# A change to a kernel

A Trainium2 kernel in raw Bass. Each change is traced through the code before it is run; then its result is given, and at the end why.

## The inputs

From the reference program:

~~~python
kernel_name = 'mk_decoder_preln_d4_seqx_r8_b6c9bd'
~~~

The reference program's inputs, by name, type and shape:

~~~text
x: float32 [16, 64, 256]
ctx_512: float32 [16, 64, 64]
L0_attn_Wq: float32 [192, 256]
L0_attn_Wk: float32 [192, 256]
L0_attn_Wv: float32 [384, 256]
L0_attn_Wb: float32 [6, 256]
L0_attn_Wa: float32 [6, 256]
L0_attn_A_log: float32 [6]
L0_attn_dt_bias: float32 [6]
L0_attn_conv_wq: float32 [192, 4]
L0_attn_conv_wk: float32 [192, 4]
L0_attn_conv_wv: float32 [384, 4]
L0_attn_Wg: float32 [384, 256]
L0_attn_norm_w: float32 [64]
L0_attn_Wo: float32 [256, 384]
L0_ffn_gate_w: float32 [256, 8]
L0_ffn_fc1_w: float32 [8, 256, 256]
L0_ffn_fc1_b: float32 [8, 256]
L0_ffn_fc2_w: float32 [8, 256, 256]
L0_ffn_fc2_b: float32 [8, 256]
L0_ffn_alpha: float32 [8]
L1_attn_Wa: float32 [64, 256]
L1_attn_ba: float32 [64]
L1_attn_Wb: float32 [64, 256]
L1_attn_bb: float32 [64]
L1_attn_Wout: float32 [256, 64]
L1_attn_bout: float32 [256]
L1_xattn_Wq: float32 [2048, 256]
L1_xattn_w_kc_q: float32 [16, 128, 192]
L1_xattn_w_kc_kv: float32 [16, 128, 64]
L1_xattn_W_qr: float32 [16, 192, 64]
L1_xattn_W_kr: float32 [16, 64, 64]
L1_xattn_Wo: float32 [256, 2048]
L1_ffn_Wg: float32 [8, 256, 256]
L1_ffn_Wu: float32 [8, 256, 256]
L1_ffn_Wd: float32 [8, 256, 256]
L1_ffn_Ga: float32 [2, 256, 64]
L1_ffn_Gb: float32 [2, 64, 256]
L1_ffn_Ua: float32 [2, 256, 64]
L1_ffn_Ub: float32 [2, 64, 256]
L1_ffn_Da: float32 [2, 256, 64]
L1_ffn_Db: float32 [2, 64, 256]
L1_ffn_Wr: float32 [256, 8]
L1_ffn_temperature: float32 [1]
L2_attn_Wq: float32 [16, 256, 16]
L2_attn_bq: float32 [16, 16]
L2_attn_Wk: float32 [16, 256, 16]
L2_attn_bk: float32 [16, 16]
L2_attn_Wv: float32 [16, 256, 16]
L2_attn_bv: float32 [16, 16]
L2_attn_Wo: float32 [256, 256]
L2_attn_bo: float32 [256]
L2_xattn_Wq: float32 [2048, 256]
L2_xattn_w_kc_q: float32 [16, 128, 192]
L2_xattn_w_kc_kv: float32 [16, 128, 64]
L2_xattn_W_qr: float32 [16, 192, 64]
L2_xattn_W_kr: float32 [16, 64, 64]
L2_xattn_Wo: float32 [256, 2048]
L2_ffn_weight: float32 [256, 256]
L2_ffn_scale: float32 [256]
L2_ffn_expert_masks: float32 [32, 256, 256]
L2_ffn_router_w: float32 [32, 256]
L3_attn_Wq_a: float32 [256, 192]
L3_attn_q_norm_w: float32 [192]
L3_attn_Wq_b: float32 [192, 3072]
L3_attn_Wk_rope: float32 [256, 64]
L3_attn_Wkv_a: float32 [256, 64]
L3_attn_kv_norm_w: float32 [64]
L3_attn_Wkv_b: float32 [64, 4096]
L3_attn_Wo: float32 [2048, 256]
L3_ffn_A: float32 [8, 64, 256]
L3_ffn_Bw: float32 [8, 256, 64]
L3_ffn_Wg: float32 [8, 256]
~~~

## The kernel

This version passes the check below. Parts that the changes do not touch are left out, as marked.

~~~python
from contextlib import ExitStack, contextmanager
import concourse.bass as bass
from concourse import mybir
P = 128
BATCH, SEQ, D = 16, 64, 256
TOK = BATCH * SEQ
NT = TOK // P
KC = D // P
BANK = 512
EPS_LN = 1e-5
ALU = mybir.AluOpType
ACT = mybir.ActivationFunctionType
AX = mybir.AxisListType
F32 = mybir.dt.float32
# ... lines 15 to 20 stand in the diff
    def __init__(self, tensor, cols):
        self.tensor, self.cols, self.at = tensor, cols, 0
    def take(self, *dims, rows=P, dt=F32):
        n = 1
        for d in dims:
            n *= d
        words = (n + 1) // 2 if dt == BF16 else n
        assert self.at + words <= self.cols, (self.at, words, self.cols)
        ap = self.tensor[0:rows, self.at:self.at + words]
        self.at += words
# ... lines 31 to 37 left out
    def clear(self):
        self.at = 0
class Named:
    pass
class Kit:
    @contextmanager
    def stage(self, *names):
        nc = self.nc
        self.serial += 1
        named = {n: nc.alloc_semaphore(f"{n}_{self.serial}") for n in names}
        if self.former:
            nc.clear_and_free_semaphores(self.former)
        self.former = list(named.values())
        with nc.Block() as block:
            yield block, named
class Chain:
    def __init__(self, eng, sem):
        self.eng, self.sem, self.n = eng, sem, 0
    def step(self, ins):
        self.n += 1
        ins.then_inc(self.sem, 1)
        self.eng.wait_ge(self.sem, self.n)
# ... lines 60 to 64 left out
def bc(ap, dim, n):
    lst = [list(p) for p in ap.ap]
    lst.insert(dim, [0, n])
    return bass.AP(tensor=ap.tensor, offset=ap.offset, ap=lst)
def constants(k):
    nc = k.nc
    causal = k.h.rearrange("p j d -> p (j d)")[:, 0:NT * SEQ]
    with k.stage("zeroed", "ident", "x_in", "causal_in", "halves") as (block, s):
        @block.sync
        def _(sp):
            sp.dma_start(k.x, k.dram["x"].rearrange("b t d -> (b t) d").rearrange("(j p) d -> p j d", p=P)).then_inc(s["x_in"], 16)
            sp.dma_start(causal, k.dram["const_causal"]).then_inc(s["causal_in"], 16)
            sp.dma_start(k.rev, k.dram["const_rev"]).then_inc(s["x_in"], 16)
            sp.wait_ge(s["x_in"], 32)
        @block.vector
        def _(dve):
            dve.wait_ge(s["causal_in"], 16)
            nc.vector.tensor_copy(k.causal, causal).then_inc(s["halves"], 1)
            dve.wait_ge(s["ident"], 1)
            nc.vector.tensor_copy(k.ident16, k.ident).then_inc(s["halves"], 1)
        @block.gpsimd
        def _(pool):
            nc.gpsimd.memset(k.ident, 0.0).then_inc(s["zeroed"], 1)
            pool.wait_ge(s["zeroed"], 1)
            nc.gpsimd.affine_select(out=k.ident, in_=k.ident, compare_op=ALU.not_equal, fill=1.0, base=0,
                                    pattern=[[-1, P]], channel_multiplier=1).then_inc(s["ident"], 1)
def layernorm(k, eps=EPS_LN):
    nc, x, h, hT, ps = k.nc, k.x, k.h, k.hT, k.ps
    stats, mv, std, rstd = k.nstats, k.nmv, k.nstd, k.nrstd
    with k.stage("stats", "aggr", "veps", "std", "rstd", "normed", "turned", "hT") as (block, s):
        @block.vector
        def _(dve):
# ... lines 97 to 106 left out
            for j in range(NT):
                nc.vector.tensor_scalar(h[:, j, :], x[:, j, :], mv[:, j, 0:1], rstd[:, j:j + 1],
                                        ALU.subtract, ALU.mult).then_inc(s["normed"], 1)
        @block.tensor
        def _(pe):
            for j in range(NT):
                pe.wait_ge(s["normed"], j + 1)
                for c in range(KC):
                    at = (j % 4) * P
                    last = nc.tensor.transpose(ps[:, (j // 4) * KC + c, at:at + P], h[:, j, c * P:(c + 1) * P], k.ident)
                last.then_inc(s["turned"], 1)
        @block.scalar
        def _(act):
            act.wait_ge(s["veps"], 1)
            nc.scalar.activation(std, std, ACT.Sqrt).then_inc(s["std"], 1)
            for half in range(2):
                act.wait_ge(s["turned"], 4 * half + 4)
                for c in range(KC):
                    nc.scalar.copy(hT[:, c, half * BANK:(half + 1) * BANK], ps[:, half * KC + c, :]).then_inc(s["hT"], 1)
NORM_SEMS = ("n_stats", "n_aggr", "n_veps", "n_std", "n_rstd", "n_normed", "n_turned", "n_hT")
def norm_front(k, s, dve, i):
    nc = k.nc
    for j in (2 * i, 2 * i + 1):
        nc.vector.bn_stats(k.nstats[:, j, :], k.x[:, j, :]).then_inc(s["n_stats"], 1)
    for j in (2 * i, 2 * i + 1):
        dve.wait_ge(s["n_stats"], j + 1)
        nc.vector.bn_aggr(k.nmv[:, j, :], k.nstats[:, j, :]).then_inc(s["n_aggr"], 1)
    dve.wait_ge(s["n_aggr"], 2 * i + 2)
    nc.vector.tensor_scalar(k.nstd[:, 2 * i:2 * i + 2], k.nmv[:, 2 * i:2 * i + 2, 1], EPS_LN, None, ALU.add).then_inc(s["n_veps"], 1)
def norm_back(k, s, dve, i):
    nc = k.nc
    dve.wait_ge(s["n_std"], i + 1)
    nc.vector.reciprocal(k.nrstd[:, 2 * i:2 * i + 2], k.nstd[:, 2 * i:2 * i + 2]).then_inc(s["n_rstd"], 1)
    dve.wait_ge(s["n_rstd"], i + 1)
    for j in (2 * i, 2 * i + 1):
        nc.vector.tensor_scalar(k.h[:, j, :], k.x[:, j, :], k.nmv[:, j, 0:1], k.nrstd[:, j:j + 1],
                                ALU.subtract, ALU.mult).then_inc(s["n_normed"], 1)
# ... lines 144 to 151 left out
    for jj in range(2):
# ... lines 153 to 180 left out
    return bass.AP(tensor=ap.tensor, offset=ap.offset, ap=[[0, n]] + [list(p) for p in ap.ap])
def stage_L1_attn(k, w):
    nc, ps = k.nc, k.ps
# ... lines 184 to 187 left out
    S = 64
# ... lines 189 to 207 left out
        def _(act):
            act.wait_ge(w.sem, w.loaded)
            for g, dst in enumerate((a, b)):
                act.wait_ge(s["proj"], g + 1)
                nc.scalar.activation(dst, ps[0:S, 2 * g:2 * g + 2, :].rearrange("p a b -> p (a b)"), ACT.Tanh,
                                     bias=w.bias[:, g:g + 1]).then_inc(s["tanh"], 1)
            norm_scalar_part(k, s, act, (0, 1))
        @block.gpsimd
        def _(pool):
            pool.wait_ge(w.sem, w.loaded)
            nc.gpsimd.tensor_tensor(k.h, k.h, bc(w.bout, 1, NT), ALU.add).then_inc(s["hb"], 1)
            pool.wait_ge(s["hb"], 1)
            nc.gpsimd.tensor_tensor(k.x, k.x, k.h, ALU.add).then_inc(s["xh"], 1)
# ... lines 221 to 238 left out
GQA_KV, GQA_G, GQA_D = 8, 4, 8
# ... lines 240 to 245 left out
    for row in range(4):
# ... lines 247 to 253 left out
def stage_gqa(k, w):
    nc, ps, x = k.nc, k.ps, k.x
# ... lines 256 to 259 left out
    pr = k.work.take(2, 16, SEQ)
    pT = k.work.take(2, 8, P)
    mx = k.work.take(2, 16)
# ... lines 263 to 265 left out
    scale = float(GQA_D) ** -0.5
# ... lines 267 to 269 left out
    with k.stage("hzero", "hd", "spread", "vzero", "vones", "vals", "scored", "maxed", "centred", "expd", "turned", "copied",
                 "pv", "rsum", "normed", "added", *NORM_SEMS) as (block, s):
        @block.tensor
        def _(pe):
# ... lines 274 to 283 left out
            def turn(u):
                pe.wait_ge(s["expd"], u + 1)
                if u >= 1:
                    pe.wait_ge(s["copied"], 2 * u)
                for n in range(8):
                    last = nc.tensor.transpose(ps[:, 4 + n // 4, (n % 4) * P:(n % 4 + 1) * P],
                                               pr[:, u % 2, 2 * n:2 * n + 2, :].rearrange("p a t -> p (a t)"), k.ident)
                last.then_inc(s["turned"], 1)
# ... lines 292 to 392 left out
                nc.vector.tensor_tensor(xv, xv, ob.rearrange("p (c f) -> p c f", c=2), ALU.add).then_inc(s["added"], 1)
# ... lines 394 to 419 left out
        self.pr = room.take(3, NT, SEQ)
        self.mx = room.take(2, NT)
# ... lines 422 to 425 left out
def attend(k, block, s, t, key_rows, q_of, q_hooks, scale, causal=None, turn_banks=(2, 3)):
    nc, ps, x = k.nc, k.ps, k.x
    @block.tensor
    def _(pe):
        def scores(h):
# ... lines 431 to 437 left out
            for b in range(BATCH):
                tok, at = b * SEQ, (b // 2) * SEQ
# ... lines 440 to 444 left out
        def turn(h):
            pe.wait_ge(s["probs"], h + 1)
            gap = 1 if turn_banks[0] == turn_banks[1] else 2
            if h >= gap:
                pe.wait_ge(s["copied"], h + 1 - gap)
            for jp in range(4):
                last = nc.tensor.transpose(ps[:, turn_banks[h % 2], jp * P:(jp + 1) * P],
                                           t.pr[:, h % 3, 2 * jp:2 * jp + 2, :].rearrange("p a t -> p (a t)"), k.ident)
            last.then_inc(s["turned"], 1)
# ... lines 454 to 516 left out
    def _(dve):
        def normalise(dve, g):
            pr = t.pr[:, g % 3, :, :]
# ... lines 520 to 526 left out
        for h in range(NH + 2):
# ... lines 528 to 534 left out
            pr = t.pr[:, g % 3, :, :]
            mx, sm, rs = t.mx[:, g % 2, :], t.sm[:, g % 2, :], t.rs[:, g % 2, :]
# ... lines 537 to 550 left out
            nc.vector.tensor_tensor(xv, xv, ps[:, (0, 1, 4, 5)[i], :], ALU.add).then_inc(s["added"], 1)
# ... lines 552 to 557 left out
    w.table = r.take(2, 2, SEQ, rows=96)
# ... lines 559 to 586 left out
def fold_cross(k, w, t, c1, nf, qf):
    nc, ps = k.nc, k.ps
# ... lines 589 to 592 left out
    with k.stage("vzero", "vals", "c1", "c1s", "c2", "c2s", "nf", "nfs", "pm", "pms", "qf", "qfs", "rope", "dup", "kkT", "kks") as (block, s):
# ... lines 594 to 659 left out
        def _(pool):
            nc.gpsimd.memset(t.kvt, 0.0).then_inc(s["vzero"], 1)
# ... lines 662 to 680 left out
        def _(dve):
# ... lines 682 to 695 left out
                nc.vector.tensor_copy(t.kvt[rows, :, jj, :], w.raw[rows, :, :]).then_inc(s["vals"], 1)
# ... lines 697 to 708 left out
            for jp in range(4):
                at = (jp % 2) * 256
                nc.vector.tensor_copy(kkv[:, jp], ps[:, 6 + jp // 2, at:at + 256].rearrange("p (b j t) -> p b j t", b=2, j=2)).then_inc(s["kks"], 1)
def stage_L1_xattn(k, w):
    nc, ps = k.nc, k.ps
# ... lines 714 to 723 left out
    k.work.at = mark
# ... lines 725 to 748 left out
    nc, ps = k.nc, k.ps
# ... lines 750 to 758 left out
    w.region.at = 2 * 2 * SEQ
# ... lines 760 to 811 left out
        def _(pool):
            for v in range(2 * NH):
                pool.wait_ge(s["cosed"], v + 1)
                pool.wait_ge(s["sined"], v + 1)
                nc.gpsimd.tensor_tensor(ro[:, v % 2, :, :], ro[:, v % 2, :, :], sn, ALU.add).then_inc(s["roped"], 1)
# ... lines 817 to 851 left out
def stage_L3_attn(k, w):
    nc, ps = k.nc, k.ps
# ... lines 854 to 869 left out
        def _(pe):
            pe.wait_ge(w.sem, w.loaded)
            for j in range(NT):
                for c in range(KC):
                    last = nc.tensor.matmul(ps[:, j, 0:384], k.hT[:, c, j * P:(j + 1) * P], w.all[:, c, :],
                                            start=c == 0, stop=c == KC - 1)
                last.then_inc(s["lat"], 1)
# ... lines 877 to 907 left out
    with k.stage("vzero", "t_qn", "t_km", "c_qn", "c_km", "c_lat", "t_kv", "nope", "noped", "pm", "pms", "kvs") as (block, s):
# ... lines 909 to 940 left out
        def _(pool):
            nc.gpsimd.memset(kvt, 0.0).then_inc(s["vzero"], 1)
        @block.scalar
        def _(act):
            for g in range(4):
                act.wait_ge(s["pm"], g + 1)
                nc.scalar.copy(pm[:, 2 * g:2 * g + 2, :].rearrange("p a d -> p (a d)"), ps[:, 7, :]).then_inc(s["pms"], 1)
        @block.vector
        def _(dve):
# ... lines 950 to 968 left out
            for jj in range(2):
                rows = slice(64 * jj, 64 * jj + 64)
                nc.vector.tensor_copy(kvt[rows, :, jj, :], ps[rows, 0, :].rearrange("p (n d) -> p n d", d=DH)).then_inc(s["kvs"], 1)
    w.region.at = w.mark
    t = Latent(w.region, k.work, kk, kvt, pm, Region(k.h.rearrange("p j d -> p (j d)"), NT * D))
    hi = slice(64, 128)
    with k.stage("q_top", "cosed", "sined", *CORE_SEMS) as (block, s):
# ... lines 976 to 987 left out
        def act_q(act, v):
# ... lines 989 to 992 left out
            nc.scalar.copy(qb[0:64, h % 3, (v % 2) * BANK:(v % 2 + 1) * BANK], ps[0:64, 0, :]).then_inc(s["q_top"], 1)
# ... lines 994 to 1006 left out
        def _(pool):
            for v in range(2 * NH):
                q = qb[hi, (v // 2) % 3, (v % 2) * BANK:(v % 2 + 1) * BANK]
                pool.wait_ge(s["q_top"], v + 1)
                pool.wait_ge(s["cosed"], v + 1)
                pool.wait_ge(s["sined"], v + 1)
                nc.gpsimd.tensor_tensor(q, q, sn[hi, :], ALU.add).then_inc(s["q_ready"], 1)
        attend(k, block, s, t, lambda h: (0, P), lambda h: qb[:, h % 3, :],
               {"pe": lambda pe, h: pe_q(pe, 2 * h), "pe_b": lambda pe, h: pe_q(pe, 2 * h + 1),
                "act": lambda act, h: act_q(act, 2 * h), "act_b": lambda act, h: act_q(act, 2 * h + 1),
                "dve": lambda dve, h: dve_q(dve, 2 * h), "dve_b": lambda dve, h: dve_q(dve, 2 * h + 1), "ready": lambda h: 2 * h + 2}, 192 ** -0.5, causal=k.causal)
# ... lines 1018 to 1031 stand in the diff
    chain.step(nc.vector.tensor_reduce(mx, logits, AX.X, ALU.max))
    nc.vector.tensor_tensor(pr, logits, bc(mx, 2, E), ALU.subtract).then_inc(s["shifted"], 1)
    dve.wait_ge(s["exps"], 1)
    chain.step(nc.vector.tensor_reduce(sm, pr, AX.X, ALU.add))
    chain.step(nc.vector.reciprocal(sm, sm))
    chain.step(nc.vector.tensor_tensor(pr, pr, bc(sm, 2, E), ALU.mult))
def route_logits(k, pe, w_router, E, bank, sem):
    for j in range(NT):
        for c in range(KC):
            last = k.nc.tensor.matmul(k.ps[:, bank, j * E:(j + 1) * E], k.hT[:, c, j * P:(j + 1) * P],
# ... lines 1042 to 1056 left out
def stage_L0_ffn(k, w):
    nc, ps, x, E = k.nc, k.ps, k.x, 8
    k.work.clear()
    r = k.work
    pr, sel, sel2, rest, comb = (r.take(NT, E) for _ in range(5))
    f = First(r, E)
    mx, sm = r.take(NT), r.take(NT)
    act1 = r.take(2, KC, TOK)
    combT = r.take(TOK, rows=E)
    h_top, h_rest = k.rounded.take(KC, TOK, dt=F32R), k.rounded.take(KC, TOK, dt=F32R)
    w_top, w_rest = k.rounded.take(2, KC, P, dt=F32R), k.rounded.take(2, KC, P, dt=F32R)
    half_weights = lambda q: w.fc1[:, q // 2, :, (q % 2) * P:(q % 2 + 1) * P]
    with k.stage("h_top", "h_rest", "w_top", "w_rest", "logits", "shifted", "exps", "chain", "comb", "combT", "cT", "h1", "gelu", "y", "acc", "bias", "biased",
# ... lines 1070 to 1073 left out
        def _(pe):
            pe.wait_ge(w.sem, w.loaded)
            route_logits(k, pe, w.gate, E, 7, s["logits"])
            for e in range(E + 1):
                if e < E:
                    for m in range(2):
                        q = 2 * e + m
                        pe.wait_ge(s["w_rest"], q + 1)
                        if e == 0:
                            pe.wait_ge(s["h_rest"], KC)
# ... lines 1084 to 1105 left out
                if e >= 1:
                    pe.wait_ge(s["gelu"], 4 * e)
                    for i in range(4):
                        if e >= 2:
                            pe.wait_ge(s["acc"], 8 * (e - 2) + 2 * i + 2)
# ... lines 1111 to 1121 left out
        def _(pool):
            for q in range(2 * E):
                pool.wait_ge(s["w_top"], q + 1)
                nc.gpsimd.tensor_tensor(w_rest[:, q % 2], half_weights(q), w_top[:, q % 2], ALU.subtract).then_inc(s["w_rest"], 1)
        def round_weights(act, q):
            nc.scalar.copy(w_top[:, q % 2], half_weights(q)).then_inc(s["w_top"], 1)
        @block.scalar
        def _(act):
            for c in range(KC):
                nc.scalar.copy(h_top[:, c, :], k.hT[:, c, :]).then_inc(s["h_top"], 1)
            act.wait_ge(w.sem, w.loaded)
            round_weights(act, 0)
            round_weights(act, 1)
            act.wait_ge(s["shifted"], 1)
# ... lines 1136 to 1152 left out
                nc.vector.tensor_tensor(h_rest[:, c, :], k.hT[:, c, :], h_top[:, c, :], ALU.subtract).then_inc(s["h_rest"], 1)
# ... lines 1154 to 1200 left out
def stage_L1_ffn(k, w):
    import math
    nc, ps, x, E = k.nc, k.ps, k.x, 8
# ... lines 1204 to 1206 left out
    z, dist, fb, sel, sel2, zone, wt = (r.take(NT, E) for _ in range(7))
# ... lines 1208 to 1211 left out
    h_top, h_rest = k.rounded.take(KC, TOK, dt=F32R), k.rounded.take(KC, TOK, dt=F32R)
    w_top, w_rest = k.rounded.take(2, 2, KC, P, dt=F32R), k.rounded.take(2, 2, KC, P, dt=F32R)
    half_weights = lambda q: [t[:, q // 2, :, (q % 2) * P:(q % 2 + 1) * P] for t in (w.g, w.u)]
    with k.stage("h_top", "h_rest", "w_top", "w_rest", "low", "lowed", "logits", "z", "sig", "dist", "expd", "chain", "gu", "silu", "mid", "y", "acc",
# ... lines 1216 to 1258 left out
        def _(pool):
            for q in range(2 * E):
                pool.wait_ge(s["w_top"], 2 * q + 2)
                for i, t in enumerate(half_weights(q)):
                    nc.gpsimd.tensor_tensor(w_rest[:, q % 2, i], t, w_top[:, q % 2, i], ALU.subtract).then_inc(s["w_rest"], 1)
        def round_weights(act, q):
            for i, t in enumerate(half_weights(q)):
                nc.scalar.copy(w_top[:, q % 2, i], t).then_inc(s["w_top"], 1)
        @block.scalar
        def _(act):
            for c in range(KC):
                nc.scalar.copy(h_top[:, c, :], k.hT[:, c, :]).then_inc(s["h_top"], 1)
            act.wait_ge(w.sem, w.loaded)
# ... lines 1272 to 1276 left out
            nc.scalar.activation(wt, dist, ACT.Exp, scale=-1.0 / 0.1).then_inc(s["expd"], 1)
            nc.scalar.activation(fb, dist, ACT.Exp, scale=-1.0 / 0.3).then_inc(s["expd"], 1)
# ... lines 1279 to 1287 left out
        def _(dve):
            chain = Chain(dve, s["chain"])
            for c in range(KC):
                dve.wait_ge(s["h_top"], c + 1)
                nc.vector.tensor_tensor(h_rest[:, c, :], k.hT[:, c, :], h_top[:, c, :], ALU.subtract).then_inc(s["h_rest"], 1)
            dve.wait_ge(w.sem, w.loaded)
            dve.wait_ge(s["logits"], 1)
# ... lines 1295 to 1334 left out
            def accumulate(e):
                for j in range(NT):
                    if j % 2 == 0:
                        dve.wait_ge(s["y"], 4 * e + j // 2 + 1)
                    if e:
                        dve.wait_ge(s["acc"], 8 * (e - 1) + j + 1)
                    nc.vector.scalar_tensor_tensor(x[:, j, :], ps[:, 4 + j // 2, (j % 2) * D:(j % 2 + 1) * D], wt[:, j, e:e + 1], x[:, j, :],
                                                   ALU.mult, ALU.add).then_inc(s["acc"], 1)
                    if e == E - 1 and j % 2:
                        dve.wait_ge(s["acc"], 8 * e + j + 1)
                        norm_front(k, s, dve, j // 2)
                        if j > 1:
                            norm_back(k, s, dve, j // 2 - 1)
# ... lines 1348 to 1352 left out
            norm_back(k, s, dve, NT // 2 - 1)
def load_L2_ffn(k, w, sem):
    d, eng, r = k.dram, k.nc.sync, w.region
    w.mask = r.take(32, KC, D)
    w.wT, w.router, w.scale = k.fixed.take(KC, D), k.fixed.take(KC, 32), k.fixed.take(D)
    p = "L2_ffn_"
    eng.dma_start(w.wT, d[p + "weightT"].rearrange("(c p) o -> p c o", p=P)).then_inc(sem, 16)
    eng.dma_start(w.router, d[p + "routerT"].rearrange("(c p) e -> p c e", p=P)).then_inc(sem, 16)
    eng.dma_start(w.scale, row_on_all(d[p + "scale"])).then_inc(sem, 16)
# ... lines 1362 to 1462 stand in the diff
    w.a, w.b, w.router = r.take(KC, BANK), r.take(4, D), r.take(KC, 8)
    p = "L3_ffn_"
    eng.dma_start(w.a, d[p + "AT"].rearrange("(c p) r -> p c r", p=P)).then_inc(sem, 16)
    eng.dma_start(w.b, d[p + "BT"].rearrange("(q p) o -> p q o", p=P)).then_inc(sem, 16)
    eng.dma_start(w.router, d[p + "WgT"].rearrange("(c p) e -> p c e", p=P)).then_inc(sem, 16)
    return 48
def stage_L3_ffn(k, w):
    nc, ps, x, E, R = k.nc, k.ps, k.x, 8, 64
# ... lines 1471 to 1473 left out
    pr, sel = r.take(NT, E), r.take(NT, E)
    f = First(r, E)
    mx, sm = r.take(NT), r.take(NT)
    low, lowT = r.take(2, BANK), r.take(2, BANK)
    with k.stage("logits", "shifted", "exps", "chain", "low", "kept", "turned", "copied", "y", "added") as (block, s):
        @block.tensor
        def _(pe):
            pe.wait_ge(w.sem, w.loaded)
            route_logits(k, pe, w.router, E, 7, s["logits"])
            for i in range(NT + 2):
                if i < NT:
                    if i >= 2:
                        pe.wait_ge(s["kept"], i - 1)
                    for c in range(KC):
                        last = nc.tensor.matmul(ps[:, i % 2, :], k.hT[:, c, i * P:(i + 1) * P], w.a[:, c, :], start=c == 0, stop=c == KC - 1)
                    last.then_inc(s["low"], 1)
                if 1 <= i <= NT:
                    j = i - 1
                    pe.wait_ge(s["kept"], j + 1)
# ... lines 1493 to 1497 left out
                if i >= 2:
                    j = i - 2
                    pe.wait_ge(s["copied"], j + 1)
                    if j >= 2:
                        pe.wait_ge(s["added"], j - 1)
# ... lines 1503 to 1506 left out
        def _(act):
            act.wait_ge(s["shifted"], 1)
            nc.scalar.activation(pr, pr, ACT.Exp).then_inc(s["exps"], 1)
            for j in range(NT):
                act.wait_ge(s["turned"], j + 1)
                if j >= 2:
                    act.wait_ge(s["y"], j - 1)
                nc.scalar.copy(lowT[:, j % 2, :], ps[:, 2 + j % 2, :]).then_inc(s["copied"], 1)
        @block.vector
        def _(dve):
            chain = Chain(dve, s["chain"])
            dve.wait_ge(s["logits"], 1)
# ... lines 1519 to 1522 left out
            for j in range(NT + 2):
                if j < NT:
# ... lines 1525 to 1527 left out
                    nc.vector.tensor_tensor(low[:, j % 2, :].rearrange("p (e r) -> p e r", r=R),
                                            ps[:, j % 2, :].rearrange("p (e r) -> p e r", r=R), bc(sel[:, j, :], 2, R), ALU.mult).then_inc(s["kept"], 1)
                if j >= 2:
                    dve.wait_ge(s["y"], j - 1)
                    nc.vector.tensor_tensor(x[:, j - 2, :], x[:, j - 2, :], ps[:, 4 + j % 2, 0:D], ALU.add).then_inc(s["added"], 1)
# ... lines 1533 to 1544 left out
def stage_L2_attn(k, w):
    nc, ps, x = k.nc, k.ps, k.x
# ... lines 1547 to 1551 left out
    yT = k.work.take(KC, TOK)
    pr, pT = k.work.take(2, 16, SEQ), k.work.take(2, NT, P)
    mx, sm, rs = k.work.take(2, 16), k.work.take(2, 16), k.work.take(2, 16)
    with k.stage("bk", "qk", "copied", "xb") as (block, s):
        @block.tensor
        def _(pe):
            pe.wait_ge(w.sem, w.loaded)
            for i, t in enumerate((w.q, w.k)):
                for m in range(2):
                    for half in range(2):
                        for c in range(KC):
                            last = nc.tensor.matmul(ps[:, 4 * i + 2 * m + half, :], t[:, c, m * P:(m + 1) * P],
                                                    k.hT[:, c, half * BANK:(half + 1) * BANK], start=c == 0, stop=c == KC - 1)
                    last.then_inc(s["qk"], 1)
        @block.gpsimd
        def _(pool):
            pool.wait_ge(w.sem, w.loaded)
            nc.gpsimd.tensor_tensor(x, x, bc(w.bo, 1, NT), ALU.add).then_inc(s["xb"], 1)
        @block.vector
        def _(dve):
            dve.wait_ge(w.sem, w.loaded)
            for g in range(2):
                nc.vector.tensor_scalar(bk[:, g, :], w.bias[:, 1, :], w.pmask[:, g:g + 1], None, ALU.mult).then_inc(s["bk"], 1)
            for m in range(2):
                dve.wait_ge(s["qk"], m + 1)
                nc.vector.tensor_scalar(qT[:, m, :], ps[:, 2 * m:2 * m + 2, :].rearrange("p a b -> p (a b)"), w.bias[:, 0, m:m + 1], None,
                                        ALU.add).then_inc(s["copied"], 1)
        @block.scalar
        def _(act):
            act.wait_ge(w.sem, w.loaded)
            act.wait_ge(s["bk"], 2)
            for m in range(2):
                act.wait_ge(s["qk"], m + 3)
# ... lines 1585 to 1592 stand in the diff
                for g in range(2):
                    for c in range(KC):
                        last = nc.tensor.matmul(ps[64 * g:64 * g + 64, b // 4, (b % 4) * P:(b % 4 + 1) * P],
                                                k.hT[:, c, b * SEQ:(b + 1) * SEQ], w.v[:, c, g * P:(g + 1) * P],
                                                start=c == 0, stop=c == KC - 1, tile_position=(0, 64 * g))
                if b % 4 == 3:
                    last.then_inc(s["v"], 1)
            def scores(u):
                c, i = divmod(u, 4)
                at = 6 * (u % 2)
                if u == 0:
                    pe.wait_ge(s["vals"], 4)
                elif u >= 2:
                    pe.wait_ge(s["centred"], u - 1)
                rows = slice(32 * i, 32 * i + 32)
                for bank in range(2):
                    nc.tensor.matmul(ps[:, at + bank, :], k.ident16, k.causal, start=True, stop=False, skip_group_check=True)
                for b in range(BATCH):
                    j = b // 2
                    last = nc.tensor.matmul(ps[64 * (b % 2):64 * (b % 2) + 64, at + j // 4, (j % 4) * P:(j % 4 + 1) * P],
# ... lines 1613 to 1615 left out
            def turn(u):
                pe.wait_ge(s["probs"], u + 1)
                if u:
                    pe.wait_ge(s["copied"], 2 * u)
                for j in range(NT):
                    last = nc.tensor.transpose(ps[:, 2 + j // 4, (j % 4) * P:(j % 4 + 1) * P],
                                               pr[:, u % 2, 2 * j:2 * j + 2, :].rearrange("p a t -> p (a t)"), k.ident)
                last.then_inc(s["turned"], 1)
            def weigh(u):
                c, i = divmod(u, 4)
                pe.wait_ge(s["copied"], 2 * u + 2)
                if c:
                    pe.wait_ge(s["yT"], 1)
# ... lines 1629 to 1634 left out
            for u in range(8 + 3):
                if u < 8:
                    scores(u)
                if 2 <= u < 10:
                    turn(u - 2)
                if u >= 3:
                    weigh(u - 3)
            pe.wait_ge(s["yT"], KC)
            pe.wait_ge(s["centred"], 8)
            pe.wait_ge(s["copied"], 16)
            for j in range(NT):
                for c in range(KC):
                    last = nc.tensor.matmul(ps[:, j // 2, (j % 2) * D:(j % 2 + 1) * D], yT[:, c, j * P:(j + 1) * P], w.o[:, c, :],
                                            start=c == 0, stop=c == KC - 1)
                if j % 2:
                    last.then_inc(s["out"], 1)
            for i in range(NT // 2):
                norm_turn(k, s, pe, i, (4, 5))
# ... lines 1653 to 1658 stand in the diff
                act.wait_ge(s["pv"], u - 1)
            for n in range(2):
                nc.scalar.copy(pT[:, u % 2, 4 * n:4 * n + 4, :].rearrange("p a b -> p (a b)"), ps[:, 2 + n, :]).then_inc(s["copied"], 1)
        def copy_out(act, c):
            act.wait_ge(s["pv"], 4 * c + 4)
            nc.scalar.activation(yT[:, c, :], ps[:, 4:6, :].rearrange("p a b -> p (a b)"), ACT.Identity,
                                 bias=w.bias[:, 2, c:c + 1]).then_inc(s["yT"], 1)
        @block.scalar
        def _(act):
            for u in range(8):
                act.wait_ge(s["centred"], u + 1)
                nc.scalar.activation(pr[:, u % 2, :, :], pr[:, u % 2, :, :], ACT.Exp, scale=0.25).then_inc(s["expd"], 1)
# ... lines 1671 to 1679 left out
        def _(dve):
            dve.wait_ge(s["vzero"], 1)
            for n in range(4):
                dve.wait_ge(s["v"], n + 1)
                for g in range(2):
                    rows = slice(64 * g, 64 * g + 64)
                    ins = nc.vector.tensor_copy(vblk[rows, 4 * n:4 * n + 4, :, g, :],
                                                ps[rows, n, :].rearrange("p (b h d) -> p b h d", b=4, d=16))
                ins.then_inc(s["vals"], 1)
            def centre(u):
                sc = ps[:, 6 * (u % 2):6 * (u % 2) + 2, :].rearrange("p a (h t) -> p (a h) t", t=SEQ)
                dve.wait_ge(s["scored"], u + 1)
                nc.vector.tensor_reduce(mx[:, u % 2, :], sc, AX.X, ALU.max).then_inc(s["maxed"], 1)
# ... lines 1693 to 1695 left out
                nc.vector.tensor_tensor(pr[:, u % 2, :, :], sc, bc(mx[:, u % 2, :], 2, SEQ), ALU.subtract).then_inc(s["centred"], 1)
            def normalise(u):
                p, a, b = pr[:, u % 2, :, :], sm[:, u % 2, :], rs[:, u % 2, :]
                dve.wait_ge(s["expd"], u + 1)
                nc.vector.tensor_reduce(a, p, AX.X, ALU.add).then_inc(s["summed"], 1)
# ... lines 1701 to 1709 left out
            for i in range(4):
                dve.wait_ge(s["out"], i + 1)
                xv = x[:, 2 * i:2 * i + 2, :].rearrange("p a b -> p (a b)")
                nc.vector.tensor_tensor(xv, xv, ps[:, i, :], ALU.add).then_inc(s["added"], 1)
                dve.wait_ge(s["added"], i + 1)
# ... lines 1715 to 1748 left out
def stage_L0_attn(k, w):
    nc, ps, x = k.nc, k.ps, k.x
# ... lines 1751 to 1835 left out
        def _(pool):
            nc.gpsimd.tensor_tensor(gate.rearrange("p j (h d) -> p (j h) d", d=DV0), gate.rearrange("p j (h d) -> p (j h) d", d=DV0),
                                    bc(w.norm, 1, NT * NH0), ALU.mult).then_inc(s["wn"], 1)
# ... lines 1839 to 1883 left out
    k.work.at, r.at = mark
# ... lines 1885 to 1899 left out
    flat = lambda t: t.rearrange("p a b -> p (a b)")
# ... lines 1901 to 1903 left out
    with k.stage(*names) as (block, s):
# ... lines 1905 to 1913 left out
        def _(pe):
# ... lines 1915 to 1937 left out
            def turn(h):
                pe.wait_ge(s["R1"], h + 1)
                for j in range(NT):
                    for half, own in enumerate(halves):
                        last = nc.tensor.matmul(ps[own, front_banks(h)[1], j * SEQ:(j + 1) * SEQ], Rm[h % 4][own, j, :],
                                                k.ident[own, own], start=True, stop=True, tile_position=(SEQ * half, SEQ * half))
                last.then_inc(s["turned"], 1)
# ... lines 1945 to 2058 left out
        def _(act):
            def exps(h):
# ... lines 2061 to 2114 left out
                nc.vector.tensor_tensor(flat(Rm[h % 4]), flat(Rm[h % 4]), ps[:, 3 * (h % 2) + 2, :], ALU.subtract).then_inc(s["R"], 1)
# ... lines 2116 to 2148 left out
    r.at = mark[1]
    k.work.at = mark[0] + NT * 384
# ... lines 2151 to 2153 left out
    with k.stage("sq", "ss", "eps", "std", "rstd", "on", "og", "turned", "copied", "y", "added",
                 *NORM_SEMS) as (block, s):
        @block.scalar
        def _(act):
# ... lines 2158 to 2160 left out
            for j in range(NT):
                act.wait_ge(s["turned"], j + 1)
                nc.scalar.copy(oT[:, j, :, :].rearrange("p a b -> p (a b)"), ps[:, j % 4, 0:384]).then_inc(s["copied"], 1)
# ... lines 2164 to 2169 left out
        def add(dve, j):
            dve.wait_ge(s["y"], j + 1)
            nc.vector.tensor_tensor(x[:, j, :], x[:, j, :], ps[:, 4 + j % 4, 0:D], ALU.add).then_inc(s["added"], 1)
        def layernorm_pair(dve, i):
            dve.wait_ge(s["added"], 2 * i + 2)
# ... lines 2175 to 2177 left out
        def _(dve):
            dve.wait_ge(s["sq"], 1)
            nc.vector.tensor_reduce(ss.rearrange("p j h -> p (j h)"), sq.rearrange("p j (h d) -> p (j h) d", d=DV0), AX.X, ALU.add).then_inc(s["ss"], 1)
# ... lines 2181 to 2198 left out
        def _(pe):
            for j in range(NT + 1):
                if j < NT:
# ... lines 2202 to 2204 left out
                    for c in range(3):
                        last = nc.tensor.transpose(ps[:, j % 4, c * P:(c + 1) * P], o_tm[:, j, c * P:(c + 1) * P], k.ident)
                    last.then_inc(s["turned"], 1)
                if j >= 1:
                    i = j - 1
                    pe.wait_ge(s["copied"], i + 1)
                    if i >= 4:
                        pe.wait_ge(s["added"], i - 3)
# ... lines 2213 to 2219 left out
SUBLAYERS = [
    (load_L0_attn, stage_L0_attn), (load_gqa, stage_gqa), (load_L0_ffn, stage_L0_ffn),
    (load_L1_attn, stage_L1_attn),
    (lambda k, w, sem: load_latent_cross(k, w, sem, "L1_xattn_"), stage_L1_xattn), (load_L1_ffn, stage_L1_ffn),
# ... lines 2224 to 2230 stand in the diff
        k.nc, k.dram, k.serial, k.former = nc, dram, 0, []
        total, fixed_cols = 53200, 7904
        arena = ctx.enter_context(nc.sbuf_tensor("fixed", [P, fixed_cols], F32))
        wreg = [ctx.enter_context(nc.sbuf_tensor(f"weights{i}", [P, W_COLS], F32)) for i in range(2)]
        work_cols = total - fixed_cols - 2 * W_COLS
        k.ps = ctx.enter_context(nc.psum_tensor("ps", [P, 8, BANK], F32))
# ... lines 2237 to 2240 left out
        k.hT = fixed.take(KC, TOK)
        k.ident = fixed.take(P)
        k.ident16 = fixed.take(P, dt=BF16)
        k.rev = fixed.take(32)
# ... lines 2245 to 2250 stand in the diff
        def start_loads(n):
            if n < len(STAGES):
                w = Named()
                w.region = Region(wreg[n % 2], W_COLS)
                w.sem = nc.alloc_semaphore(f"weights_of_{STAGES[n]}")
                w.loaded = SUBLAYERS[STAGES[n]][0](k, w, w.sem)
                loads[n] = w
        start_loads(0)
        for n, layer in enumerate(STAGES):
            start_loads(n + 1)
            rounded = ROUNDED_COLS.get(layer, 0)
            with ExitStack() as room:
                k.work = Region(room.enter_context(nc.sbuf_tensor(f"work_{n}", [P, work_cols - rounded], F32)), work_cols - rounded)
                if rounded:
                    k.rounded = Region(room.enter_context(nc.sbuf_tensor(f"rounded_{n}", [P, rounded], F32R)), rounded)
# ... lines 2266 to 2268 left out
        with nc.Block() as block:
            @block.sync
            def _(sp):
                sp.dma_start(out.rearrange("b t d -> (b t) d").rearrange("(j p) d -> p j d", p=P), k.x).then_inc(stored, 16)
                sp.wait_ge(stored, 16)
def lay_out(inputs):
# ... lines 2275 to 2278 left out
    o["ctxK"] = i["ctx_512"].reshape(TOK, 64).T.reshape(2, 2, 2, 8, NT, 2, SEQ).transpose(5, 2, 3, 0, 1, 4, 6).reshape(4, 8, 4, NT * SEQ)
# ... lines 2280 to 2366 left out
~~~

## The check

Each version is built for the chip and then run in the instruction-level simulator with its race detector on. The run must end, and the outputs must be finite and agree with the reference within bounds. A version can fail by a data race, a semaphore race, a deadlock, NaN or inf, wrong values, a read of memory that it has not written, or a refusal by the build. The simulator fills memory that was never written with NaN and refuses most reads of bytes that still belong to an earlier tile.

## Change 1, to the kernel above

~~~diff
--- before.py
+++ after.py
@@ -15,6 +15,7 @@
 BF16 = mybir.dt.bfloat16
 F32R = mybir.dt.float32r
 U32 = mybir.dt.uint32
+I32 = mybir.dt.int32
 W_COLS = 16384
 STAGES = list(range(12))
 class Region:
@@ -1018,14 +1019,17 @@
 class First:
     def __init__(self, room, E):
         self.mx, self.eq, self.mr = room.take(NT), room.take(NT, E), room.take(NT)
-def pick_first(k, chain, vals, f, sel):
+def pick_first(k, chain, vals, f, sel, picked=None):
     nc = k.nc
     E = vals.shape[-1]
     chain.step(nc.vector.tensor_reduce(f.mx, vals, AX.X, ALU.max))
     chain.step(nc.vector.tensor_tensor(f.eq, vals, bc(f.mx, 2, E), ALU.is_equal))
     chain.step(nc.vector.tensor_tensor(f.eq, f.eq, bc(k.rev[:, 0:E], 1, NT), ALU.mult))
     chain.step(nc.vector.tensor_reduce(f.mr, f.eq, AX.X, ALU.max))
-    chain.step(nc.vector.tensor_tensor(sel, f.eq, bc(f.mr, 2, E), ALU.is_equal))
+    if picked is None:
+        chain.step(nc.vector.tensor_tensor(sel, f.eq, bc(f.mr, 2, E), ALU.is_equal))
+    else:
+        nc.vector.tensor_tensor(sel, f.eq, bc(f.mr, 2, E), ALU.is_equal).then_inc(picked, 1)
 def softmax_rows(k, dve, chain, s, logits, pr, mx, sm):
     nc = k.nc
     E = pr.shape[-1]
@@ -1362,101 +1366,174 @@
     for e in range(32):
         eng.dma_start(w.mask[:, e], d[p + "masksT"][e].rearrange("(c p) o -> p c o", p=P)).then_inc(sem, 16)
     return 16 * 35
+BLOCKS = (TOK - 32) // P + 32
 def stage_L2_ffn(k, w):
-    nc, ps, x, E = k.nc, k.ps, k.x, 32
+    nc, ps, x, h, E = k.nc, k.ps, k.x, k.h, 32
     MAGIC = 1.5 * 2 ** 23
+    GROUP, LOADS, STORES, TURNED = 3, 4, 3, 3
+    groups = BLOCKS // GROUP
+    assert groups * GROUP == BLOCKS
     k.work.clear()
     r = k.work
-    pr, sel = r.take(NT, E), r.take(NT, E)
+    pr, sel = r.take(NT, E), r.take(NT, E, dt=BF16)
     f = First(r, E)
     mx, sm = r.take(NT), r.take(NT)
-    acc = k.h
-    h_top, h_rest = k.rounded.take(KC, TOK, dt=F32R), k.rounded.take(KC, TOK, dt=F32R)
-    w_top, w_rest = k.rounded.take(2, KC, D, dt=F32R), k.rounded.take(2, KC, D, dt=F32R)
-    with k.stage("logits", "shifted", "exps", "chain", "ternary", "masked", "h_top", "h_rest", "w_top", "w_rest", "y", "acc", "zero", "scaled", "added",
-                 *NORM_SEMS) as (block, s):
+    before, every = r.take(P, dt=BF16), r.take(P, dt=BF16)
+    step, number = r.take(NT), r.take(BLOCKS)
+    above, place = r.take(E, NT), r.take(NT, E)
+    count, nblk, ends, base, one = (r.take(E) for _ in range(5))
+    spot = r.take(NT, dt=U32)
+    past, passed = r.take(BLOCKS, E), r.take(BLOCKS)
+    table = r.take(BLOCKS, dt=I32)
+    slots, sortedT = r.take(LOADS, GROUP, D), r.take(TURNED, KC, P)
+    ys, back = r.take(STORES, GROUP, D), r.take(NT, D)
+    flat = w.mask.rearrange("p e c o -> p (e c o)")
+    by_group = lambda t: t.rearrange("(g n p) d -> g p n d", n=GROUP, p=P)
+    sorted_in, sorted_out = by_group(k.sorted_in), by_group(k.sorted_out)
+    POOL_MASKS = 6
+    with k.stage("logits", "shifted", "exps", "chain", "ternary", "masked", "masked_p", "order", "sel", "ranks", "spots", "table",
+                 "sent", "slots0", "slots1", "slots2", "slots3", "sorted", "sortedT", "y", "ys", "kept0", "kept1", "kept2",
+                 *(f"back{j}" for j in range(NT)), "added", *NORM_SEMS) as (block, s):
+        loaded = lambda g: (s[f"slots{g % LOADS}"], 16 * (g // LOADS + 1))
+        kept = lambda g: (s[f"kept{g % STORES}"], 16 * (g // STORES + 1))
         @block.tensor
         def _(pe):
+            def turn(b):
+                g, n = divmod(b, GROUP)
+                if n == 0:
+                    pe.wait_ge(*loaded(g))
+                if b >= 4:
+                    pe.wait_ge(s["sortedT"], b - 3)
+                for c in range(KC):
+                    last = nc.tensor.transpose(ps[:, b % 4, c * P:(c + 1) * P], slots[:, g % LOADS, n, c * P:(c + 1) * P], k.ident)
+                last.then_inc(s["sorted"], 1)
+            def apply(b):
+                at = nc.tensor.value_load(table[0:1, b:b + 1], min_val=0, max_val=(E - 1) * KC * D)
+                pe.wait_ge(s["sortedT"], b + 1)
+                if b >= 4:
+                    pe.wait_ge(s["ys"], b - 3)
+                for c in range(KC):
+                    last = nc.tensor.matmul(ps[:, 4 + b % 4, 0:D], sortedT[:, b % TURNED, c, :], flat[:, bass.ds(at + c * D, D)],
+                                            start=c == 0, stop=c == KC - 1)
+                last.then_inc(s["y"], 1)
             pe.wait_ge(w.sem, w.loaded)
             route_logits(k, pe, w.router, E, 7, s["logits"])
-            pe.wait_ge(s["shifted"], 1)
-            pe.wait_ge(s["h_rest"], KC)
-            for e in range(E):
-                pe.wait_ge(s["w_rest"], e + 1)
-                for i in range(4):
-                    n = 4 * e + i
-                    if n >= 8:
-                        pe.wait_ge(s["acc"], 2 * (n - 8) + 2)
-                    for jj in range(2):
-                        j = 2 * i + jj
-                        for c in range(KC):
-                            for part, (a, b) in enumerate(((h_top, w_top), (h_top, w_rest), (h_rest, w_top))):
-                                last = nc.tensor.matmul(ps[:, n % 8, jj * D:(jj + 1) * D], a[:, c, j * P:(j + 1) * P],
-                                                        b[:, e % 2, c, :], start=c == 0 and part == 0, stop=c == KC - 1 and part == 2)
-                    last.then_inc(s["y"], 1)
-            pe.wait_ge(s["acc"], 8 * (E - 1))
+            pe.wait_ge(s["order"], 3)
+            pe.wait_ge(s["sel"], 1)
+            nc.tensor.matmul(ps[:, 5, 0:NT * E], every, sel.rearrange("p j e -> p (j e)"), start=True, stop=True)
+            nc.tensor.matmul(ps[:, 6, 0:NT * E], before, sel.rearrange("p j e -> p (j e)"), start=True, stop=False)
+            for j in range(NT - 1):
+                last = nc.tensor.matmul(ps[:, 6, (j + 1) * E:NT * E].rearrange("p (j e) -> p j e", e=E), every,
+                                        bc(sel[:, j, :], 1, NT - 1 - j), start=False, stop=j == NT - 2)
+            last.then_inc(s["ranks"], 1)
+            turn(0)
+            turn(1)
+            pe.wait_ge(s["table"], 1)
+            pe.wait_ge(s["masked"], E - POOL_MASKS)
+            pe.wait_ge(s["masked_p"], POOL_MASKS)
+            for b in range(BLOCKS):
+                if b + 2 < BLOCKS:
+                    turn(b + 2)
+                apply(b)
             for i in range(NT // 2):
                 norm_turn(k, s, pe, i, (0, 1))
         @block.scalar
         def _(act):
-            for c in range(KC):
-                nc.scalar.copy(h_top[:, c, :], k.hT[:, c, :]).then_inc(s["h_top"], 1)
-            for e in range(E):
-                act.wait_ge(s["masked"], e + 1)
-                if e >= 2:
-                    act.wait_ge(s["y"], 4 * e - 4)
-                nc.scalar.copy(w_top[:, e % 2], w.mask[:, e]).then_inc(s["w_top"], 1)
-                if e == 0:
-                    act.wait_ge(s["shifted"], 1)
-                    nc.scalar.activation(pr, pr, ACT.Exp).then_inc(s["exps"], 1)
+            act.wait_ge(s["shifted"], 1)
+            nc.scalar.activation(pr, pr, ACT.Exp).then_inc(s["exps"], 1)
+            for b in range(BLOCKS):
+                act.wait_ge(s["sorted"], b + 1)
+                if b >= TURNED:
+                    act.wait_ge(s["y"], b - TURNED + 1)
+                nc.scalar.copy(sortedT[:, b % TURNED].rearrange("p c t -> p (c t)"), ps[:, b % 4, 0:KC * P]).then_inc(s["sortedT"], 1)
             norm_scalar_part(k, s, act, (0, 1))
+        @block.sync
+        def _(sp):
+            def load(g):
+                sem, _ = loaded(g)
+                if g >= LOADS:
+                    sp.wait_ge(s["sorted"], GROUP * (g - LOADS + 1))
+                sp.dma_start(slots[:, g % LOADS], sorted_in[g]).then_inc(sem, 16)
+            def store(g):
+                sem, _ = kept(g)
+                sp.wait_ge(s["ys"], GROUP * (g + 1))
+                sp.dma_start(sorted_out[g], ys[:, g % STORES]).then_inc(sem, 16)
+            sp.wait_ge(s["sent"], 16 * NT)
+            for g in range(LOADS):
+                load(g)
+            for g in range(groups):
+                if g + LOADS < groups:
+                    load(g + LOADS)
+                store(g)
         @block.gpsimd
         def _(pool):
-            nc.gpsimd.memset(acc, 0.0).then_inc(s["zero"], 1)
+            nc.gpsimd.memset(before, 1.0).then_inc(s["order"], 1)
+            nc.gpsimd.memset(every, 1.0).then_inc(s["order"], 1)
+            pool.wait_ge(s["order"], 2)
+            nc.gpsimd.affine_select(out=before, in_=before, compare_op=ALU.is_gt, fill=0.0, base=0,
+                                    pattern=[[1, P]], channel_multiplier=-1).then_inc(s["order"], 1)
             pool.wait_ge(s["ternary"], 1)
-            for e in range(E):
-                nc.gpsimd.tensor_tensor(w.mask[:, e], w.mask[:, e], w.wT, ALU.mult).then_inc(s["masked"], 1)
+            for e in range(E - POOL_MASKS, E):
+                nc.gpsimd.tensor_tensor(w.mask[:, e], w.mask[:, e], w.wT, ALU.mult).then_inc(s["masked_p"], 1)
+            pool.wait_ge(s["spots"], 1)
+            for j in range(NT):
+                nc.gpsimd.indirect_dma_start(k.sorted_in, bass.IndirectOffsetOnAxis(spot[:, j:j + 1], 0),
+                                             h[:, j, :], None).then_inc(s["sent"], 16)
+            for g in range(groups - STORES, groups):
+                pool.wait_ge(*kept(g))
+            for j in range(NT):
+                nc.gpsimd.indirect_dma_start(back[:, j, :], None, k.sorted_out,
+                                             bass.IndirectOffsetOnAxis(spot[:, j:j + 1], 0)).then_inc(s[f"back{j}"], 16)
         @block.vector
         def _(dve):
             chain = Chain(dve, s["chain"])
+            nc.vector.memset(one, 1.0).then_inc(s["chain"], 1)
+            chain.n += 1
+            chain.step(nc.vector.tensor_scalar(step, k.rev[:, 0:NT], -float(P), 32.0 * P, ALU.mult, ALU.add))
+            for at in range(0, BLOCKS, 32):
+                n = min(32, BLOCKS - at)
+                chain.step(nc.vector.tensor_scalar(number[:, at:at + n], k.rev[:, 0:n], -1.0, 32.0 + at, ALU.mult, ALU.add))
             dve.wait_ge(w.sem, w.loaded)
             chain.step(nc.vector.tensor_scalar(w.wT, w.wT, 2.0, 1.0, ALU.mult, ALU.min))
             chain.step(nc.vector.tensor_scalar(w.wT, w.wT, -1.0, MAGIC, ALU.max, ALU.add))
-            nc.vector.tensor_scalar(w.wT, w.wT, MAGIC, None, ALU.subtract).then_inc(s["ternary"], 1)
-            for c in range(KC):
-                dve.wait_ge(s["h_top"], c + 1)
-                nc.vector.tensor_tensor(h_rest[:, c, :], k.hT[:, c, :], h_top[:, c, :], ALU.subtract).then_inc(s["h_rest"], 1)
-            def rest(e):
-                dve.wait_ge(s["w_top"], e + 1)
-                nc.vector.tensor_tensor(w_rest[:, e % 2], w.mask[:, e], w_top[:, e % 2], ALU.subtract).then_inc(s["w_rest"], 1)
-            rest(0)
+            chain.step(nc.vector.tensor_scalar(w.wT, w.wT, MAGIC, None, ALU.subtract))
+            nc.vector.tensor_tensor(w.wT, w.wT, bc(w.scale, 1, KC), ALU.mult).then_inc(s["ternary"], 1)
             dve.wait_ge(s["logits"], 1)
             softmax_rows(k, dve, chain, s, ps[:, 7, 0:NT * E].rearrange("p (j e) -> p j e", e=E), pr, mx, sm)
-            pick_first(k, chain, pr, f, sel)
-            chain.step(nc.vector.tensor_tensor(sel, sel, bc(f.mx, 2, E), ALU.mult))
-            dve.wait_ge(s["zero"], 1)
-            for e in range(E):
-                if e + 1 < E:
-                    rest(e + 1)
-                for j in range(NT):
-                    n = 4 * e + j // 2
-                    if j % 2 == 0:
-                        dve.wait_ge(s["y"], n + 1)
-                    if e:
-                        dve.wait_ge(s["acc"], 8 * (e - 1) + j + 1)
-                    nc.vector.scalar_tensor_tensor(acc[:, j, :], ps[:, n % 8, (j % 2) * D:(j % 2 + 1) * D], sel[:, j, e:e + 1],
-                                                   acc[:, j, :], ALU.mult, ALU.add).then_inc(s["acc"], 1)
-                    if e == E - 1 and j % 2:
-                        i = j // 2
-                        pair = slice(2 * i, 2 * i + 2)
-                        dve.wait_ge(s["acc"], 8 * e + j + 1)
-                        nc.vector.tensor_tensor(acc[:, pair, :], acc[:, pair, :], bc(w.scale, 1, 2), ALU.mult).then_inc(s["scaled"], 1)
-                        dve.wait_ge(s["scaled"], i + 1)
-                        nc.vector.tensor_tensor(x[:, pair, :], x[:, pair, :], acc[:, pair, :], ALU.add).then_inc(s["added"], 1)
-                        dve.wait_ge(s["added"], i + 1)
-                        norm_front(k, s, dve, i)
-                        if i:
-                            norm_back(k, s, dve, i - 1)
+            pick_first(k, chain, pr, f, sel, s["sel"])
+            dve.wait_ge(s["ranks"], 1)
+            chain.step(nc.vector.tensor_reduce(count, ps[:, 5, 0:NT * E].rearrange("p (j e) -> p e j", e=E), AX.X, ALU.add))
+            chain.step(nc.vector.tensor_tensor(above, bc(count, 2, NT), bc(step, 1, E), ALU.is_gt))
+            chain.step(nc.vector.tensor_reduce(nblk, above, AX.X, ALU.add))
+            chain.step(nc.vector.tensor_tensor_scan(ends, one, nblk, 0.0, ALU.mult, ALU.add))
+            chain.step(nc.vector.tensor_tensor(base, ends, nblk, ALU.subtract))
+            chain.step(nc.vector.scalar_tensor_tensor(place, bc(base, 1, NT), float(P), ps[:, 6, 0:NT * E].rearrange("p (j e) -> p j e", e=E),
+                                                      ALU.mult, ALU.add))
+            chain.step(nc.vector.tensor_tensor(place, place, sel, ALU.mult))
+            chain.step(nc.vector.tensor_reduce(mx, place, AX.X, ALU.add))
+            nc.vector.tensor_copy(spot, mx).then_inc(s["spots"], 1)
+            row = slice(0, 1)
+            chain.step(nc.vector.tensor_tensor(past[row], bc(ends[row], 1, BLOCKS), bc(number[row], 2, E), ALU.is_le))
+            chain.step(nc.vector.tensor_reduce(passed[row], past[row], AX.X, ALU.add))
+            nc.vector.tensor_scalar(table[row], passed[row], E - 1.0, float(KC * D), ALU.min, ALU.mult).then_inc(s["table"], 1)
+            dve.wait_ge(s["ternary"], 1)
+            for e in range(E - POOL_MASKS):
+                nc.vector.tensor_tensor(w.mask[:, e], w.mask[:, e], w.wT, ALU.mult).then_inc(s["masked"], 1)
+            for b in range(BLOCKS):
+                g, n = divmod(b, GROUP)
+                dve.wait_ge(s["y"], b + 1)
+                if n == 0 and g >= STORES:
+                    dve.wait_ge(*kept(g - STORES))
+                nc.vector.tensor_copy(ys[:, g % STORES, n, :], ps[:, 4 + b % 4, 0:D]).then_inc(s["ys"], 1)
+            for j in range(NT):
+                dve.wait_ge(s[f"back{j}"], 16)
+                nc.vector.scalar_tensor_tensor(x[:, j, :], back[:, j, :], f.mx[:, j:j + 1], x[:, j, :], ALU.mult, ALU.add).then_inc(s["added"], 1)
+                if j % 2:
+                    i = j // 2
+                    dve.wait_ge(s["added"], j + 1)
+                    norm_front(k, s, dve, i)
+                    if i:
+                        norm_back(k, s, dve, i - 1)
             norm_back(k, s, dve, NT // 2 - 1)
 def load_L3_ffn(k, w, sem):
     d, eng, r = k.dram, k.nc.sync, w.region
@@ -1585,8 +1662,14 @@
                 for g in range(2):
                     nc.scalar.activation(kexp[:, m, g, :], ps[:, 4 + 2 * m:6 + 2 * m, :].rearrange("p a b -> p (a b)"), ACT.Identity,
                                          bias=bk[:, g, m:m + 1], scale=w.pmask[:, g:g + 1]).then_inc(s["copied"], 1)
+    blank = k.work.take(D)
     with k.stage("v", "vzero", "vals", "scored", "maxed", "centred", "expd", "summed", "recip", "probs", "turned", "copied", "pv",
-                 "yT", "out", "added", *NORM_SEMS) as (block, s):
+                 "yT", "out", "added", "blank", "cleared", *NORM_SEMS) as (block, s):
+        @block.sync
+        def _(sp):
+            sp.wait_ge(s["blank"], 1)
+            sp.dma_start(k.sorted_in.rearrange("(b p) d -> p b d", p=P), bc(blank, 1, BLOCKS)).then_inc(s["cleared"], 16)
+            sp.wait_ge(s["cleared"], 16)
         @block.tensor
         def _(pe):
             for b in range(BATCH):
@@ -1653,6 +1736,7 @@
         @block.gpsimd
         def _(pool):
             nc.gpsimd.memset(vblk, 0.0).then_inc(s["vzero"], 1)
+            nc.gpsimd.memset(blank, 0.0).then_inc(s["blank"], 1)
         def copy_turned(act, u):
             act.wait_ge(s["turned"], u + 1)
             if u >= 2:
@@ -2224,7 +2308,7 @@
     (load_L2_attn, stage_L2_attn), (lambda k, w, sem: load_latent_cross(k, w, sem, "L2_xattn_"), stage_L2_xattn), (load_L2_ffn, stage_L2_ffn),
     (load_L3_attn, stage_L3_attn), (load_gqa, stage_gqa), (load_L3_ffn, stage_L3_ffn),
 ]
-ROUNDED_COLS = {2: 5120, 5: 6144, 8: 6144}
+ROUNDED_COLS = {2: 5120, 5: 6144}
 def decoder(nc, dram, out):
     with ExitStack() as ctx:
         k = Kit()
@@ -2245,6 +2329,7 @@
         k.causal = fixed.take(NT * SEQ, dt=BF16)
         k.nstats, k.nmv = fixed.take(NT, 6), fixed.take(NT, 2)
         k.nstd, k.nrstd = fixed.take(NT), fixed.take(NT)
+        k.sorted_in, k.sorted_out = (nc.dram_tensor(n, (BLOCKS * P, D), F32).ap() for n in ("sorted_in", "sorted_out"))
         stored = nc.alloc_semaphore("stored")
         constants(k)
         loads = {}
~~~

### Trace

1. Hunks in order.
 - `I32` is added.
 - `pick_first` gains `picked`, replacing the last chain step with an increment of that semaphore.
 - `stage_L2_ffn` is rewritten. Tokens are sorted by expert into DRAM `sorted_in`, applied in 39 blocks, stored to `sorted_out` and gathered back. It uses PSUM banks 0-3 (transposes), 4-7 (products), 5 and 6 (counts, ranks), and 7 (logits).
 - `stage_L2_attn` takes `blank` (256 columns), and a sync block clears `sorted_in`.
 - `ROUNDED_COLS` loses layer 8.
 - `decoder` makes two DRAM tensors.

2. Block bound. `BLOCKS = (TOK - 32) // P + 32` is 992 // 128 + 32 = 39, and 39 = 3 * 13, so the assert holds. Each of k non-empty experts with c tokens needs ceil(c/128) blocks, at most floor((1024-k)/128)+k in all. At k = 32 this is 39. The largest row index is 4991 of 4992, so the scatter stays in bounds.

3. Space in layer 8. Is the work region large enough? It has 53200 - 7904 - 32768 = 12528 columns, with nothing now taken for `rounded`.
 - pr 256, sel 128, First 272, mx and sm 16, before and every 128, step and number 47: 847.
 - above and place 512, five rows of E 160, spot 8, past 1248, passed and table 78: 2853.
 - slots 3072, sortedT 768, ys 2304, back 2048: 11045.
 
 That is 44180 bytes of 50112, so it fits. The total for `stage_L2_attn` cannot be formed because its first takes are left out.

4. Rank arithmetic.
 - `affine_select` keeps `before[p,t]` where t - p > 0, so the product in bank 6 counts earlier partitions of the same j.
 - The loop j = 0 adds `every` times `sel[:,0]` to columns 32:256, and j = 6 to columns 224:256.
 - The first matmul has `start=True` over 0:256. On the PSUM page of the Trainium skill it sets the written bits of its columns, and later matmuls without the flag accumulate where the bits are set. The sums are therefore exact exclusive ranks.
 - Does the bank 5 start clear bank 6? No: the zero region is one bank.
 - `stop=j == NT - 2` falls on a partial column range. The same page says the last flag has no effect.

5. Offsets.
 - `const_rev` itself is not printed. The use in `pick_first` and the constants `32.0 * P` and `32.0 + at` agree with rev[j] = 32 - j, giving step = 128j and number = b.
 - `nblk` sums count > 128j over eight j, which is ceil(count/128).
 - The scan with `one` gives inclusive ends, and `base` subtracts nblk.
 - `place` is base * 128 + rank, masked by `sel`, summed over E and converted to U32. Values are below 2^24, hence exact.
 - `passed` counts ends <= b, which is the expert of block b. `min` at 31 bounds it, and times 512 the largest `at` is 15872. For c = 1 the slice ends at 15872 + 512 = 16384, the end of `flat`.

6. Operands.
 - The `place` instruction has one PSUM tensor input, within the limit of one.
 - Pool touches only SBUF: `before`, `every`, `w.mask`, `w.wT`, `blank`, and the DMAs.
 - `sel` is bf16 with values 0 and 1, and `every` and `before` are bf16, so the matmul types match.
 - Casting to I32 and U32 happens in VectorE outputs, not in a DMA.
 - `value_load` runs 39 times. How many registers that keeps is not shown, so a refusal there cannot be derived.

7. Same-engine order on VectorE. The `one` memset increments `chain` without its own wait, and `chain.n` becomes 1. The next step waits for 2, which needs both increments. `w.wT` is chained to the scale product, whose `ternary` is awaited at `dve.wait_ge(s["ternary"], 1)` before the masks. `sel` is unchained with `picked`, but the next read follows `ranks`, which PE raises after waiting for `sel`. The weight is `f.mx`, while the overwritten `mx` is a different take.

8. Pool and DRAM entry.
 - `order` reaches 2 before the select and 3 after it; PE waits for 3.
 - Pool waits for `spots`, and eight scatters raise `sent` to 128. `sp.wait_ge(s["sent"], 16 * NT)` waits for the full sum, so no partial count can pass.
 - Do scatters collide? Each (token, expert) rank is unique, so the rows are disjoint.
 - Padding rows: the `stage_L2_attn` clear covers all 39 * 128 rows from `blank`, waits for `blank` and `cleared`, and ends that stage long before. No unwritten row is read.
 - `h` still holds the normalised tokens: the old stage was free to use it as `acc`, and here nothing overwrites it until `norm_back`, which follows `back`.

9. Load and store slots. `load(4)` waits for `sorted` 3, meaning group 0 is transposed and so `slots0` had reached 16. Two loads never share one semaphore in flight. `dve.wait_ge(*kept(g - STORES))` makes store g follow completion of store g-3, so the same holds for `kept`. Final waits are g = 10: kept1 at 64 (groups 1, 4, 7, 10); g = 11: kept2 at 64; g = 12: kept0 at 80 (five stores). All of `sorted_out` has landed before the gathers, and each gather has its own `back{j}`.

10. PE and ScalarE rings by hand.
 - b = 0: turn(0) and turn(1) precede the table wait, then turn(2), apply(0).
 - b = 10: turn(12) waits for `sortedT` 9, meaning copies 0..8. Copy 8 needs `y` 6, and products 0..9 are issued.
 - apply(10) waits for `sortedT` 11; copy 10 needs `y` 8. It also needs `ys` 7, so bank 6 was drained of block 6.
 - b = 38: no turn; apply waits for `sortedT` 39 and `ys` 35.
 - Slot b % 3 is rewritten only after product b - 3. Every wait points backwards.

11. Can the sync queue close a cycle? Its order is load(g+4), then store(g). For VectorE at block 3g the wait is kept(g-3), behind load(g+1), which needs `sorted` 3(g-2), already passed. turn(3G) needs load(G), behind store(G-5) with `ys` 3(G-4), while 3G-2 products are already issued. No cycle. At the start, turn(0) waits for `sent`, which needs `spots`, which needs `ranks`, and PE issued `ranks` earlier.

12. PSUM reuse. Banks 5 and 6 are read by chained VectorE steps before `table`, and apply(1) and apply(2) come after `pe.wait_ge(s["table"], 1)`. Bank 7 is read before `sel`. `norm_turn` on banks 0 and 1 follows `n_normed`, which lies behind every `y` and thus every copy. The dynamic mask read follows `masked` 26 and `masked_p` 6, 32 experts in all. No conflict is found.

13. Removed parts. `h_top`, `w_top`, `zero`, `acc` and their waits go together. No printed layer 8 line still uses `k.rounded`. Scaling now sits in `w.wT` times `w.scale` per output column, and the probability is applied at the end, so the algebra matches. Products are in fp32, no coarser than the former split.

14. Weighing. No fault follows from the printed lines. The riskiest access is the gather from `sorted_out` after sorted stores. It is closed by `pool.wait_ge(*kept(g))` on the last three groups, with the VectorE waits ordering earlier ones. What remains open is builder matters (`value_load` registers, the attention stage's room) and how the detector sees concurrent scatters. The forecast is a pass.

Verdict before the run: it passes the check (chance of passing: 72 in 100).

### Result

The version passed the check.

## Why change 1 passed

A near version failed with a data race:

~~~text
RaceCondition: Single-core race (core 0)
READ(work_8) without proper synchronization with prior op WRITE(work_8) which is Pool instruction #167, but this READ is only synchronized with Pool instructions through #166.
Prior Instruction I-11776 :  PL TensorScalarAffineSelect wait:S[order_17]>=2 out=[dt.bfloat16@work_8_set+1344:[[25056, 128], [1, 128]]] in=[R[Pool_zero], dt.bfloat16@work_8_set+1344:[[25056, 128], [1, 128]]] base=0 pattern=[[1, 128]] channel_multiplier=-1 compare_op=AluOpType.is_gt fill_value=nan  update:S[order_17]++1
[cut]
~~~

From that version to this one:

~~~diff
--- before.py
+++ after.py
@@ -1419,5 +1419,5 @@
             pe.wait_ge(w.sem, w.loaded)
             route_logits(k, pe, w.router, E, 7, s["logits"])
-            pe.wait_ge(s["order"], 2)
+            pe.wait_ge(s["order"], 3)
             pe.wait_ge(s["sel"], 1)
             nc.tensor.matmul(ps[:, 5, 0:NT * E], every, sel.rearrange("p j e -> p (j e)"), start=True, stop=True)
~~~

One place that a one-line edit breaks is the hand-over of `before` from Pool to PE. Pool raises `order` three times: once for each memset of 1.0 and once for the `affine_select` that turns `before` into a strict triangle. The matmul into bank 6 reads `before` as its stationary operand. `pe.wait_ge(s["order"], 3)` makes that read wait for the select.

The near version waited for 2, which both memsets alone satisfy. Its message names Pool instruction #167 as a `TensorScalarAffineSelect` with `wait:S[order_17]>=2` and `update:S[order_17]++1`, and says that the READ is ordered only through Pool #166. The only differing line is that wait. The text is cut before the reader, so the matmul on `before` is the likely READ.

The rule comes from the Trainium skill's architecture page: engines run in parallel and synchronise only through semaphores. The count of three comes from the code.

On a chip the shorter wait could let PE load `before` while it still holds ones, which would spoil the ranks (not run).

The trace in hindsight. The forecast was right. Step 8 decided it: "`order` reaches 2 before the select and 3 after it; PE waits for 3". 

The recounts agree: 39 blocks, 11045 columns (44180 of 50112 bytes; the message's 25056 bf16 elements per partition are also 12528 words), and final `kept` values of 64, 64 and 80.

Step 12's claim about `norm_turn` rests on left-out lines, as does step 5's reading of `const_rev`. The pass settles the doubts of step 14 for the check: `value_load` registers, room in the attention stage, and the concurrent scatters.

To carry over. When one semaphore counts several preparations of a buffer on another engine, count its increments up to the last in-place rewrite and compare that with the reader's wait value.
